# A change to a kernel

A Trainium2 kernel in raw Bass. Each change is traced through the code before it is run; then its result is given, and at the end why.

## The inputs

From the reference program:

~~~python
kernel_name = 'mk_xattn_ffn_d4_seqx_r8_a664a6'
~~~

The reference program's inputs, by name, type and shape:

~~~text
x: float32 [8, 128, 128]
ctx_1024: float32 [8, 128, 128]
mask_Bx1xSxS2_bk0: bool [8, 1, 128, 128]
L0_xattn_Wq: float32 [128, 128]
L0_xattn_Wk: float32 [128, 128]
L0_xattn_Wv: float32 [128, 128]
L0_xattn_Wo: float32 [128, 128]
L0_ffn_Ws: float32 [128, 8]
L0_ffn_bs: float32 [8]
L0_ffn_W1: float32 [8, 128, 512]
L0_ffn_b1: float32 [8, 512]
L0_ffn_W2: float32 [8, 512, 128]
L0_ffn_b2: float32 [8, 128]
L1_xattn_W_q: float32 [128, 128]
L1_xattn_W_k: float32 [128, 128]
L1_xattn_W_v: float32 [128, 128]
L1_xattn_W_proj: float32 [128, 128]
L1_xattn_b_proj: float32 [128]
L1_ffn_w_gate: float32 [384, 128]
L1_ffn_w_up: float32 [384, 128]
L1_ffn_w_down: float32 [128, 384]
L2_xattn_Wq: float32 [128, 128]
L2_xattn_bq: float32 [128]
L2_xattn_Wkv: float32 [128, 256]
L2_xattn_bkv: float32 [256]
L2_xattn_Wo: float32 [128, 128]
L2_xattn_bo: float32 [128]
L2_ffn_centroids: float32 [8, 128]
L2_ffn_ln_g: float32 [8, 128]
L2_ffn_ln_b: float32 [8, 128]
L2_ffn_W1: float32 [8, 128, 512]
L2_ffn_b1: float32 [8, 512]
L2_ffn_W2: float32 [8, 512, 128]
L2_ffn_b2: float32 [8, 128]
L3_xattn_Wq: float32 [16, 128, 8]
L3_xattn_bq: float32 [16, 8]
L3_xattn_Wk: float32 [16, 128, 8]
L3_xattn_bk: float32 [16, 8]
L3_xattn_Wv: float32 [16, 128, 8]
L3_xattn_bv: float32 [16, 8]
L3_xattn_Wo: float32 [128, 128]
L3_xattn_bo: float32 [128]
L3_ffn_routers: float32 [4, 128, 16]
L3_ffn_W1: float32 [16, 128, 512]
L3_ffn_W2: float32 [16, 512, 128]
~~~

## The kernel

This version passes the check below. Parts that the changes do not touch are left out, as marked.

~~~python
import concourse.bass as bass
from concourse import mybir
from contextlib import ExitStack
F32 = mybir.dt.float32
BF16 = mybir.dt.bfloat16
I32 = mybir.dt.int32
U32 = mybir.dt.uint32
U8 = mybir.dt.uint8
ALU = mybir.AluOpType
ACT = mybir.ActivationFunctionType
AX = mybir.AxisListType
P = 128
B = 8
D = 128
H, DH = 16, 8
ROWS = 16
HC = 8
HV = 4
KB = 4
PHASES = 2 * 8 + 3
F = 512
FC = F // P
QF = 384
QC = QF // P
E8, E16 = 8, 16
SB = 32
NS = P // SB
XG = 8
GS = E16 * SB // P
GD = B * P // SB // NS
NB = GD * NS
NG = GS + GD
NG8 = E8 * SB // P + GD
ORDER = [g for n in range(GS) for g in (n, GS + 2 * n, GS + 2 * n + 1)]
ORDER8 = ORDER[0:3 * (E8 * SB // P)] + list(range(GS + 2 * (E8 * SB // P), NG))
CAP = 128
RW = 2 * P + 4
PAD_ID = B * P
# ... lines 39 to 45 stand in the diff
EPS = 1e-5
MAGIC = 1.5 * 2.0 ** 23
OWN = 4096.0
QMAX = 32767.0
WMAX = 7.0
TINY = 1e-12
class Link:
    def __init__(self, sem):
        self.sem, self.n, self.turn = sem, 0, 0
    def __call__(self, eng, ins):
        ins.then_inc(self.sem, 1)
        self.n += 1
        eng.wait_ge(self.sem, self.turn + self.n)
    def enter(self, i, start, per):
        self.at, self.per, self.turn = self.n, per, (i - start) * per
    def leave(self, turns):
        assert self.n - self.at == self.per, (self.n - self.at, self.per)
        self.n, self.turn = self.at + self.per * turns, 0
class Mix:
    def __init__(self, layer, kind, E, nb, before, par, xt, logits, exps, route):
        self.layer, self.kind, self.E, self.nb = layer, kind, E, nb
        self.before, self.par = before, par
        self.xt, self.logits, self.exps, self.route = xt, logits, exps, route
    def stored(self, j, p):
        return 16 * self.par[p] + 8 * (j - p)
    def all_stored(self, p):
        return 16 * (self.par[p] + (self.nb + 1 - p) // 2)
M0 = Mix(0, "gelu", E8, B, 0, (0, 0), 1, 0, 0, None)
M1 = Mix(2, "relu", E8, NG8, B, None, 5, 1, 1, 0)
MC = [Mix(3, "silu", E16, NG, B + NG8 + NG * i, None, 7, 2, 1 + i, 1 + i) for i in range(NT)]
TIE = -(2.0 ** -25)
def build(nc, a, out):
    ctx = ExitStack()
    with ctx:
        def sb(name, shape, dt=F32):
            return ctx.enter_context(nc.sbuf_tensor(name, shape, dt))
        sems = {}
        def S(name):
            if name not in sems:
                sems[name] = ctx.enter_context(nc.semaphore(name))
            return sems[name]
        def due(n):
            return not (isinstance(n, int) and n <= 0)
        x = sb("x", [P, B, D])
        xn = sb("xn", [P, B, D])
        xnT = sb("xnT", [P, B * P])
        ctxT = sb("ctxT", [P, B * P])
        KT = sb("KT", [P, 2, B, P])
        Va = sb("Va", [P, B, H, DH + 1])
        Qa = sb("Qa", [P, 2, P])
        Mp = sb("Mp", [P, H, ROWS])
        rs = sb("rs", [P, H])
        o_sb = sb("o_sb", [P, D])
        oT = sb("oT", [P, P])
        scr = sb("scr", [P, 3 * QC * B * P])
        PT = [scr[:, 0:2048].rearrange("p (c n) -> p c n", c=2), scr[:, 6144:8192].rearrange("p (c n) -> p c n", c=2)]
        QT = scr[:, 2048:4096].rearrange("p (c b q) -> p c b q", c=2, b=B)
        Km = scr[:, 4096:6144].rearrange("p (u c v k) -> p u c v k", u=KB, c=2, v=2)
        hot = scr[:, 4096:8192].bitcast(BF16).rearrange("p (e b s) -> p e b s", e=E8, b=B)
        probs = scr[:, 4096:5120].rearrange("p (b e k) -> p b e k", b=B, e=E8)
        prob1 = probs[:, :, :, 0]
# ... lines 107 to 112 stand in the diff
        craw = scr[:, 0:B * D].rearrange("p (b d) -> p b d", b=B)
        fill = sb("fill", [P, B, P], BF16)
        spareb = fill[:, 0:4, :].rearrange("p b k -> p (b k)")
        unmasked = sb("unmasked", [P, B], BF16)
        eps1 = sb("eps1", [P, B])
        mask8 = sb("mask8", [P, B, P], U8)
        wq = sb("wq", [P, 4, H, ROWS])
        wk = sb("wk", [P, 4, H, ROWS])
        wv = sb("wv", [P, 4, D])
        wo = sb("wo", [P, 4, D])
        bcol = sb("bcol", [P, 8, 2])
        bv = sb("bv", [P, 2, D])
        bo = sb("bo", [P, 3, D])
        ident = sb("ident", [P, P])
        identb = sb("identb", [P, P], BF16)
        tri = sb("tri", [P, P], BF16)
        ones = sb("ones", [P, P])
        onesb = sb("onesb", [P, P], BF16)
        hmask = sb("hmask", [P, HC])
        hmask4 = sb("hmask4", [P, HV])
        hmask2 = sb("hmask2", [P, 2])
        ind = sb("ind", [P, 2, 2, HC * P], BF16)
        half = sb("half", [P, B])
        spare = sb("spare", [P, 1])
        stats = sb("stats", [P, B, 6])
        mv = sb("mv", [P, B, 2])
        rstd = sb("rstd", [P, B])
        big = sb("big", [P, 4 * E8 * F])
        wraw = big[:, 2 * E8 * F:2 * E8 * F + 1280].rearrange("p (n d) -> p n d", n=10)
        wqr = big[:, 2 * E8 * F + 1280:2 * E8 * F + 2432].rearrange("p (n k) -> p n k", n=3)
        W1 = {0: big[:, 0:E8 * F], 2: big[:, 2 * E8 * F:3 * E8 * F], 3: big[:, 0:E16 * F]}
        W2 = {0: big[:, E8 * F:2 * E8 * F], 2: big[:, 3 * E8 * F:4 * E8 * F], 3: big[:, E16 * F:2 * E16 * F]}
        b1r = sb("b1r", [P, E8, F])
        b2r = sb("b2r", [P, E8, D])
        nb1 = sb("nb1", [P, FC + 1, E8])
        nbd = scr[:, 8320:8320 + GD * (FC + 1) * NS].rearrange("p (q c u) -> p q c u", q=GD, c=FC + 1)
        b28 = sb("b28", [E8, D])
        b2p = sb("b2p", [E8, D])
        lnT = sb("lnT", [P, 2, E8])
        b8 = sb("b8", [E8, F])
        e8w = sb("e8w", [E8, 3, D])
        rw = sb("rw", [P, 2, E8])
        rw16 = sb("rw16", [P, NT, E16])
        bs8 = sb("bs8", [P, E8])
        lg = sb("lg", [P, NG * E16])
        lt = sb("lt", [P, NG * E16])
        ohb = sb("ohb", [P, (NG + 1) * E16], BF16)
        r1 = sb("r1", [P, NG])
        wtop = sb("wtop", [P, NG])
        erev = sb("erev", [P, E16])
        c1 = sb("c1", [P, E16])
        blocks = sb("blocks", [P, E16 + 1])
        before = sb("before", [P, E16 + 1])
        own = sb("own", [P, P], BF16)
        slotf = sb("slotf", [P, NG])
        jrow = sb("jrow", [1, NB])
        iot = scr[:, 8448:8448 + P].bitcast(I32)
        iotp = sb("iotp", [P, 1], I32)
        lanes = sb("lanes", [P, P], BF16)
        row = sb("row", [P, 1])
        tiles = sb("tiles", [P, B])
        rowi = sb("rowi", [P, NG], I32)
        groups = sb("groups", [P, NG], BF16)
        far = sb("far", [P, E16])
        blank = sb("blank", [P, 2, NG], BF16)
        jcmp = scr[0:1, 7040:7040 + NB * E16].rearrange("p (j e) -> p j e", j=NB)
        bef = sb("bef", [1, NB])
        be = sb("be", [1, NB], I32)
        lane = sb("lane", [P, NG], BF16)
# ... lines 182 to 196 left out
        kv = sb("kv", [P, len(BITS)], I32)
# ... lines 198 to 201 left out
        cnt = sb("cnt", [P, 1])
        enough = sb("enough", [P, 1], BF16)
# ... lines 204 to 206 left out
        xn2 = scr[:, 2048:3072].rearrange("p (b d) -> p b d", b=B)
        toki = scr[:, 0:B * P].bitcast(I32)
        tokf = scr[:, 1024:1024 + B * P]
        oh = scr[:, 2048:4096].rearrange("p (a t) -> p a t", a=2)
        ohT = scr[0:E8, 1024:1024 + B * P]
# ... lines 212 to 215 left out
        W1d = [KTf[:, 0:2 * F], KTf[:, 2 * F:4 * F], scr[:, 7296:7296 + 2 * F],
# ... lines 217 to 220 left out
        xsg = scr[:, 0:1024].rearrange("p (a d) -> p a d", a=XG)
        ysg = scr[:, 1024:1024 + NG * D].rearrange("p (a d) -> p a d", a=NG)
        yt = scr[:, 3072:4096].rearrange("p (b d) -> p b d", b=B)
        lane1 = scr[:, 4096:4608].bitcast(BF16).rearrange("p (s b) -> p s b", b=B)
        hsg = scr[:, 4608:5632].rearrange("p (a f) -> p a f", a=2)
        hTg = scr[:, 5632:6656].rearrange("p (a f) -> p a f", a=2)
        group1 = scr[:, 6656:6656 + B * NG // 2].bitcast(BF16).rearrange("p (b g) -> p b g", b=B)
        tokg = scr[:, 6720:6720 + B * NG].bitcast(BF16).rearrange("p (b n g) -> p b n g", b=B, n=2)
        rows = scr[:, 0:NG * RW].rearrange("p (g c) -> p g c", g=NG)
        lanen = scr[:, 3120:3888].bitcast(BF16).rearrange("p (s b) -> p s b", b=NG)
        groupn = scr[:, 3888:3960].bitcast(BF16).rearrange("p (b g) -> p b g", b=NG)
        fromg = scr[:, 3960:4104].bitcast(BF16).rearrange("p (b n g) -> p b n g", b=NG, n=2)
        wg = scr[:, 4104:4320].bitcast(BF16).rearrange("p (b g n) -> p b g n", b=NG, n=3)
# ... lines 234 to 255 left out
        QG, QU, QV = (scr[:, QC * B * P * n:QC * B * P * (n + 1)].rearrange("p (c t) -> p c t", c=QC) for n in range(3))
# ... lines 257 to 259 left out
        psum = ctx.enter_context(nc.psum_tensor("psum", [P, 8, 512], F32))
        bank = [psum[:, n, :] for n in range(8)]
# ... lines 262 to 269 left out
        def pair(u):
            return psum[:, u:u + 2, :].rearrange("p a n -> p (a n)")
# ... lines 272 to 294 left out
        def act_xnT(act, m):
            for n in range(2):
                act.wait_ge(S("xnT_ps"), 2 * m + n + 1)
                act.activation(xnT[:, 512 * n:512 * n + 512], bank[n], ACT.Copy).then_inc(S("xnT_copied"), 1)
        def act_attention(act, L):
# ... lines 300 to 312 left out
            def copy_oU(i):
# ... lines 314 to 316 left out
                act.activation(oU[:, :], bank[6], ACT.Copy).then_inc(S("oU_copied"), 1)
            def copy_oT(i):
                act.wait_ge(S("oT_ps"), n0 + i + 1)
                act.activation(oT[:, :], outs(i)[:, 0:P], ACT.Copy).then_inc(S("oT_copied"), 1)
            copies(KT, "k_ps", "k_copied", 4 + L, range(4))
            for n in range(2):
                act.wait_ge(S("xnT_ps"), 2 * XT[L] + n + 1)
                act.activation(xnT[:, 512 * n:512 * n + 512], bank[6 * n], ACT.Copy).then_inc(S("xnT_copied"), 1)
# ... lines 325 to 370 left out
        def dve_attention(dve, link, L):
# ... lines 372 to 408 left out
            if L == 1:
                dve.wait_ge(S("late_copied"), 6)
# ... lines 411 to 419 left out
            for i in range(B + 2):
                if L == 0 and i == B - 1:
                    dve.wait_ge(S("fill_ready"), 1)
                    with nc.allow_low_precision(reason="a maximum of two values that 16 bits hold"):
# ... lines 424 to 467 left out
        def pe_xnT(pe, m, ready, n):
            for b in range(B):
# ... lines 470 to 472 left out
                ins = pe.transpose(bank[b // 4][:, P * (b % 4):P * (b % 4) + P], xn[:, b, :], ident[:, :])
                if b % 4 == 3:
                    ins.then_inc(S("xnT_ps"), 1)
        def pe_attention(pe, L):
            n0 = B * L
            if L == 1:
# ... lines 479 to 481 left out
                pe.wait_ge(S("late_copied"), 1)
# ... lines 483 to 491 left out
            def phase(p, n):
# ... lines 493 to 508 left out
                if scoring:
                    for s in (n, n + 2):
                        rows = slice(32 * s, 32 * s + 32)
                        ins = pe.matmul(bank[2 * c + s // 2][:, 2 * P * n:2 * P * n + 2 * P], QT[rows, c, i, :],
                                        Km[rows, i % KB, c, :, :].rearrange("p v k -> p (v k)"),
# ... lines 514 to 516 left out
                if weighing:
                    for v in range(2):
                        for s in (1 - n, 3 - n):
                            rows = slice(32 * s, 32 * s + 32)
                            k = P * (2 * (1 - n) + v)
                            ins = pe.matmul(bank[WU + s // 2][:, k:k + P], Km[rows, j % KB, d, v, :], Qa[rows, d, :],
# ... lines 523 to 547 left out
            def turn_maxima(i):
# ... lines 549 to 552 left out
                for c in range(2):
                    ins = pe.transpose(bank[7][:, P * c:P * c + P], Mpf[:, P * c:P * c + P], ident[:, :])
# ... lines 555 to 568 left out
            def turn_outputs(i):
# ... lines 570 to 574 left out
                for g in range(4):
                    ins = pe.transpose(turned(i)[:, P * g:P * g + P], oU[:, P * g:P * g + P], ident[:, :])
                ins.then_inc(S("avs_ps"), 1)
            def out_transpose(i):
                pe.wait_ge(S("o_ready"), n0 + i + 1)
                pe.transpose(outs(i)[:, 0:P], o_sb[:, :], ident[:, :]).then_inc(S("oT_ps"), 1)
# ... lines 581 to 584 left out
            def turn(n):
                for b in HALVES[n]:
                    pe.wait_ge(S("xn_ready"), XR[L] + b + 1)
                    ins = pe.transpose(bank[6 * n][:, P * (b % 4):P * (b % 4) + P], xn[:, b, :], ident[:, :])
# ... lines 589 to 677 left out
        def pe_blocks(pe, m, pick):
            n0 = m.before
            w1, w2 = W1[m.layer], W2[m.layer]
            def tokens(j, p):
# ... lines 682 to 684 left out
                pe.transpose(bank[0][:, 0:P], xs[:, p, :], ident[:, :]).then_inc(S("xsT_ps"), 1)
# ... lines 686 to 690 left out
            def transposes(j):
# ... lines 692 to 694 left out
                for c in range(FC):
                    ins = pe.transpose(bank[2][:, P * c:P * c + P], hs[:, P * c:P * c + P], ident[:, :])
# ... lines 697 to 759 left out
                dve.wait_ge(S("y_ps"), n0 + j + 1)
                if due(j - 1):
                    dve.wait_ge(S("combined"), j - 1)
                dve.wait_ge(S("indices"), j + 1)
                dve.tensor_scalar(oh[:, p, :], tokf, idxf[:, bass.ds(j, 1)], rv[:, bass.ds(j, 1)],
                                  ALU.is_equal, ALU.mult)
                dve.tensor_tensor(ys[:, p, :], bank[3][:, 0:D], bias, ALU.add).then_inc(S("y_ready"), 1)
            def step(j, p, ok):
                if ok(-1):
                    copy_hT(j - 1)
                if ok(1):
                    copy_xsT(j + 1, 1 - p)
                if ok(0):
                    hidden(j)
                if ok(-1):
                    outputs(j - 1, 1 - p)
                if 0 <= j < E8 - 4:
                    hots(j + 4)
                if 0 <= j < E8 - 3:
                    chosen(j + 3)
            steps(m.nb, -1, m.nb + 1, step)
        def pe_logits(pe, k, router, E, tiles=range(B)):
            for b in tiles:
                if b % 4 == 0:
                    pe.wait_ge(S("xnT_copied"), 2 * k.xt + b // 4 + 1)
                ins = pe.matmul(bank[4][:, E * b:E * b + E], xnT[:, P * b:P * b + P], router, start=True, stop=True)
            if b == B - 1:
                ins.then_inc(S("logits"), 1)
        def pe_counts(pe, k, E):
            pe.wait_ge(S("onehot"), k.route + 1)
            pe_prefix(pe, E, own_marked=True).then_inc(S("counts"), 1)
        def pe_prefix(pe, E, own_marked=False):
            pe.matmul(bank[5][:, 0:B * E], tri[:, :], ohb[:, 0:B * E], start=True, stop=False)
            if own_marked:
                pe.matmul(bank[5][:, 0:B * E], own[:, :], ohb[:, 0:B * E], start=False, stop=False)
            for b in range(B - 1):
                n = B - 1 - b
                pe.matmul(bank[5][:, E * b + E:B * E].rearrange("p (b e) -> p b e", b=n), onesb[:, :],
                          ohb[:, E * b:E * b + E].unsqueeze(1).to_broadcast([P, n, E]),
                          start=False, stop=b == B - 2)
            for b in range(B):
                ins = pe.matmul(bank[5][:, 256:256 + E], onesb[:, :], ohb[:, E * b:E * b + E],
                                start=b == 0, stop=b == B - 1)
            return ins
        def dve_softmax(dve, link, k, E, bias=None):
            v = lambda t: t[:, 0:B * E].rearrange("p (b e) -> p b e", b=B)
            dve.wait_ge(S("logits"), k.logits + 1)
            if bias is None:
                link(dve, dve.tensor_copy(lg[:, 0:B * E], bank[4][:, 0:B * E]))
            else:
                link(dve, dve.tensor_tensor(v(lg), v(bank[4]), bias.unsqueeze(1).to_broadcast([P, B, E]), ALU.add))
            link(dve, dve.tensor_reduce(r1[:, 0:B].unsqueeze(2), v(lg), AX.X, ALU.max))
            dve.tensor_tensor(v(lg), v(lg), r1[:, 0:B].unsqueeze(2).to_broadcast([P, B, E]), ALU.subtract
                              ).then_inc(S("logits_shifted"), 1)
            dve.wait_ge(S("logits_exp"), k.exps + 1)
            link(dve, dve.tensor_reduce(r1[:, 0:B].unsqueeze(2), v(lt), AX.X, ALU.add))
            link(dve, dve.reciprocal(r1[:, 0:B], r1[:, 0:B]))
            r1w = r1[:, 0:B].unsqueeze(2).to_broadcast([P, B, E]).unsqueeze(3).to_broadcast([P, B, E, ROWS])
            return dve.tensor_tensor(probs, v(lt).unsqueeze(3).to_broadcast([P, B, E, ROWS]), r1w, ALU.mult)
        def act_softmax(act, k, E):
            act.wait_ge(S("logits_shifted"), k.exps + 1)
            act.activation(lt[:, 0:B * E], lg[:, 0:B * E], ACT.Exp).then_inc(S("logits_exp"), 1)
        def pe_choice(pe):
            pe_xnT(pe, 1, "xn_ready", B)
            unread(pe, 5, 3)
            pe_logits(pe, M0, rw[:, 0, :], E8)
            pe_later_weights(pe)
            pe.wait_ge(S("probs"), 1)
            for b in range(B):
                ins = pe.transpose(bank[6 + b // 4][:, P * (b % 4):P * (b % 4) + P],
                                   probs[:, b, :, :].rearrange("p e k -> p (e k)"), ident[:, :])
            ins.then_inc(S("probsT"), 1)
            pe.wait_ge(S("fill_ready"), 2)
            pe.wait_ge(S("late_copied"), 2)
            for b in range(B):
                ins = pe.matmul(bank[2 + b // 4][:, P * (b % 4):P * (b % 4) + P], fill[:, b, :], identb[:, :], start=True, stop=True)
            ins.then_inc(S("late_ps"), 1)
            pe.wait_ge(S("tokens_numbered"), 2)
            pe.wait_ge(S("late_copied"), 5)
            for r in range(len(BITS)):
                pe.wait_ge(S("enough"), r + 1)
                pe.matmul(bank[4 + r % 2][:, 400 + r:401 + r], same[:, :], enough[:, :], start=True, stop=True
                          ).then_inc(S("digit_ps"), 1)
                if r + 1 < len(BITS):
                    unread(pe, 0, 4)
            pe.wait_ge(S("pick_step"), 1)
            pe.transpose(bank[4][:, P:2 * P], low.bitcast(F32).to_broadcast([P, P]), ident[:, :]
                         ).then_inc(S("pick_ps"), 1)
            pe.wait_ge(S("late_copied"), 6)
            pe.wait_ge(S("pick_step"), 2)
            pe_prefix(pe, E16).then_inc(S("pick_ps"), 1)
            pe.wait_ge(S("tokens_numbered"), 3)
            def pick(e):
                pe.wait_ge(S("pick_step"), e + 3)
                if e > 1:
                    pe.wait_ge(S("indices"), e - 1)
                for b in range(B):
                    ins = pe.matmul(bank[5 - e % 2][:, 320 + 5 * e:325 + 5 * e], hot[:, e, b, :], tv[:, e, b, :],
                                    start=b == 0, stop=b == B - 1)
                ins.then_inc(S("pick_ps"), 1)
            for e in range(3):
                pick(e)
                if e > 0:
                    unread(pe, 3, 4 * e)
            pe.wait_ge(S("sums_clear"), 1)
            pe_blocks(pe, M0, pick)
# ... lines 866 to 872 stand in the diff
                last = dve.tensor_scalar(kvm[:, r:r + 1], kv[:, r + 1:r + 2], -2.0 ** BITS[r], None, ALU.add)
            link(dve, last)
            rows = psum[:, 6:8, :].rearrange("p a n -> p (a n)")
# ... lines 876 to 884 stand in the diff
                test(r, limit)
                if r > 0:
                    link(dve, dve.scalar_tensor_tensor(lowf[:, 0:1], digit(r - 1), -2.0 ** BITS[r - 1], lowf[:, 0:1], ALU.add, ALU.add))
                link(dve, dve.tensor_tensor(lowf[:, 1:2], lowf[:, 0:1], kvm[:, r:r + 1], ALU.add))
                dve.wait_ge(S("digit_ps"), r + 1)
                link(dve, dve.tensor_tensor(cand, digit(r), lowf[:, 1:2], ALU.add))
                limit = cand
            r = WHOLE
            test(r, cand)
            link(dve, dve.scalar_tensor_tensor(lowf[:, 0:1], digit(r - 1), -2.0 ** BITS[r - 1], lowf[:, 0:1], ALU.add, ALU.add))
            link(dve, dve.tensor_scalar(lowf[:, 1:2], lowf[:, 0:1], -2.0 ** BITS[r], None, ALU.add))
            dve.wait_ge(S("digit_ps"), r + 1)
            link(dve, dve.tensor_tensor(low, digit(r), lowf[:, 1:2], ALU.add))
            link(dve, dve.tensor_tensor(cand, low, kv[:, r + 1:r + 2], ALU.bitwise_or))
            for r in range(WHOLE + 1, len(BITS)):
                test(r, cand)
                if r + 1 < len(BITS):
                    link(dve, dve.tensor_tensor(base, low, kv[:, r + 1:r + 2], ALU.bitwise_or))
                dve.wait_ge(S("digit_ps"), r + 1)
                link(dve, dve.tensor_scalar(delta, digit(r), -2.0 ** BITS[r], None, ALU.add))
                if r + 1 < len(BITS):
                    link(dve, dve.tensor_tensor(cand, base, delta, ALU.bitwise_or))
                    link(dve, dve.tensor_tensor(low, low, delta, ALU.bitwise_or))
                else:
                    dve.tensor_tensor(low, low, delta, ALU.bitwise_or).then_inc(S("pick_step"), 1)
            dve.memset(psum[:, 6:8, :], 0.0).then_inc(S("sums_clear"), 1)
            over = ohb[:, 0:B * E16].rearrange("p (b g e) -> p b g e", b=B, g=2)
            dve.wait_ge(S("pick_ps"), 1)
            limits = bank[4][:, P:2 * P].rearrange("p (e k) -> p e k", e=E8)[:, :, 0].unsqueeze(1).to_broadcast([P, B, E8])
            dve.tensor_tensor(over[:, :, 0, :], prob1, limits, ALU.is_gt)
            dve.tensor_tensor(over[:, :, 1, :], prob1, limits, ALU.is_equal).then_inc(S("pick_step"), 1)
            dve.wait_ge(S("pick_ps"), 2)
            ahead = bank[5][:, 0:P].rearrange("p (b g e) -> p b g e", b=B, g=2)
            link(dve, dve.tensor_scalar(c1[:, 0:E8], bank[5][:, 256:256 + E8], -1.0, float(CAP), ALU.mult, ALU.add))
            need = c1[:, 0:E8].unsqueeze(1).to_broadcast([P, B, E8])
            dve.tensor_tensor(ties[:, 0], ahead[:, :, 1, :], need, ALU.min)
            link(dve, dve.tensor_tensor(ties[:, 1], ahead[:, :, 1, :], need, ALU.is_lt))
            dve.tensor_tensor(ties[:, 1], ties[:, 1], over[:, :, 1, :], ALU.mult)
            link(dve, dve.scalar_tensor_tensor(ties[:, 0], ties[:, 0], 2.0 * P, ahead[:, :, 0, :], ALU.add, ALU.add))
            link(dve, dve.tensor_tensor(ties[:, 1], ties[:, 1], over[:, :, 0, :], ALU.add))
            link(dve, dve.scalar_tensor_tensor(ties[:, 2], ties[:, 1], -2.0 * P, ties[:, 0], ALU.mult, ALU.add))
            def hots(e):
                for b in range(B):
                    ins = dve.tensor_scalar(hot[:, e, b, :], lanes[:, :], ties[:, 2, b, e:e + 1], None, ALU.is_equal)
                ins.then_inc(S("pick_step"), 1)
            def chosen(e):
                c = bank[5 - e % 2][:, 320 + 5 * e:325 + 5 * e]
                dve.wait_ge(S("pick_ps"), e + 3)
                dve.tensor_reduce(idxf[:, e:e + 1], c[:, 0:2], AX.X, ALU.add)
                dve.tensor_reduce(rv[:, e:e + 1], c[:, 2:5], AX.X, ALU.add)
                dve.tensor_scalar(idx[:, e:e + 1], c[:, 0:1], c[:, 1:2], None, ALU.add).then_inc(S("indices"), 1)
            dve.wait_ge(S("tokens_numbered"), 3)
            for e in range(4):
                hots(e)
                if e > 0:
                    chosen(e - 1)
            dve_blocks(dve, link, M0, hots, chosen)
            dve.wait_ge(S("combined"), M0.nb)
            def add(n):
                xv = x[:, 4 * n:4 * n + 4, :].rearrange("p b d -> p (b d)")
                dve.tensor_tensor(xv, xv, bank[6 + n], ALU.add).then_inc(S("x_combined"), 1)
                dve.wait_ge(S("x_combined"), n + 1)
            sum_and_normalise(dve, link, XL[1], add)
        def pool_choice(pool, link):
            def gather(j):
                p = j % 2
                if due(j - 1):
                    pool.wait_ge(S("xsT_ps"), j - 1)
                pool.indirect_dma_start(xs[:, p, :], None, xn_d[:, :], bass.IndirectOffsetOnAxis(idx[:, j:j + 1], 0)
                                        ).then_inc(S(f"gathered{p}"), 16)
            pool.wait_ge(S("fill_ready"), 2)
            link(pool, pool.tensor_scalar(eps1[:, :], unmasked[:, :], -2.0 ** 20, EPS, ALU.mult, ALU.add))
            link(pool, pool.iota(toki, [[1, B * P]], 0, 0))
            pool.tensor_copy(tokf, toki).then_inc(S("tokens_numbered"), 1)
            pool.tensor_copy(same.rearrange("p (e k) -> p e k", e=HC), hmask[:, :].unsqueeze(2).to_broadcast([P, HC, ROWS])
                             ).then_inc(S("tokens_numbered"), 1)
            pool.tensor_scalar(tv[:, :, :, 0], blank[:, 0, 0:B].unsqueeze(1).to_broadcast([P, E8, B]), float(B * P), None,
                               ALU.subtract)
            pool.tensor_copy(tv[:, :, :, 1], row[:, 0:1].unsqueeze(2).to_broadcast([P, E8, B]))
            pool.wait_ge(S("probs"), 1)
            p = prob1.rearrange("p b e -> p e b")
            link(pool, pool.tensor_copy(tv[:, :, :, 2], p))
            link(pool, pool.tensor_tensor(prest, p, tv[:, :, :, 2], ALU.subtract))
            link(pool, pool.tensor_copy(tv[:, :, :, 3], prest))
            link(pool, pool.tensor_tensor(prest, prest, tv[:, :, :, 3], ALU.subtract))
            pool.tensor_copy(tv[:, :, :, 4], prest).then_inc(S("tokens_numbered"), 1)
            pool.wait_ge(S("xn_stored"), 16)
            for j in range(B):
                pool.wait_ge(S("indices"), j + 1)
                gather(j)
        def dve_quantised_weights(dve, link):
            v = wqr[:, :, :].rearrange("p n (k i) -> p (n k) i", i=32)
            wide = lambda t: t[:, :].unsqueeze(2).to_broadcast([P, 36, 32])
            flat = wqr[:, :, :].rearrange("p n k -> p (n k)")
            dve.wait_ge(S("ld_wqr"), 48)
            link(dve, dve.tensor_reduce(wsc[:, :].unsqueeze(2), v, AX.X, ALU.max, apply_absolute_value=True))
            link(dve, dve.tensor_scalar(wsc[:, :], wsc[:, :], 1.0 / WMAX, TINY, ALU.mult, ALU.max))
            link(dve, dve.reciprocal(wrc[:, :], wsc[:, :]))
            link(dve, dve.tensor_tensor(v, v, wide(wrc), ALU.mult))
            link(dve, dve.tensor_scalar(flat, flat, WMAX, -WMAX - 1.0, ALU.min, ALU.max))
            link(dve, dve.tensor_scalar(flat, flat, MAGIC, MAGIC, ALU.add, ALU.subtract))
            dve.tensor_tensor(v, v, wide(wsc), ALU.mult).then_inc(S("wq4"), 1)
        def pe_later_weights(pe):
            pe.wait_ge(S("ld_wt"), 64)
            for n in range(4):
                ins = pe.transpose(bank[2][:, P * n:P * n + P], wraw[:, 6 + n, :], ident[:, :])
            ins.then_inc(S("late_ps"), 1)
            pe.wait_ge(S("ld_e8w"), 48)
            for n in range(3):
                ins = pe.transpose(bank[3][:, E8 * n:E8 * n + E8], e8w[:, n, :], ident[0:E8, 0:E8])
            ins.then_inc(S("late_ps"), 1)
            pe.wait_ge(S("wq4"), 1)
            pe.wait_ge(S("xnT_copied"), 4)
            for n in range(3):
                for t in range(QC):
                    ins = pe.transpose(bank[[0, 1, 5][n]][:, P * t:P * t + P], wqr[:, n, P * t:P * t + P], ident[:, :])
                ins.then_inc(S("late_ps"), 1)
        def act_later_weights(act):
            act.wait_ge(S("late_ps"), 1)
            for n, dst in enumerate((wq[:, 1, :, 0:DH], wk[:, 1, :, 0:DH])):
                act.activation(dst, bank[2][:, P * n:P * n + P].rearrange("p (h d) -> p h d", h=H), ACT.Copy)
            act.activation(wv[:, 1, :], bank[2][:, 2 * P:3 * P], ACT.Copy)
            act.activation(wo[:, 1, :], bank[2][:, 3 * P:4 * P], ACT.Copy).then_inc(S("late_copied"), 1)
            act.wait_ge(S("late_ps"), 2)
            act.activation(lnT[:, :, :].rearrange("p n e -> p (n e)"), bank[3][:, 0:2 * E8], ACT.Copy)
            act.activation(nb1[:, FC, :], bank[3][:, 0:E8], ACT.Copy)
            act.activation(rw[:, 1, :], bank[3][:, 2 * E8:3 * E8], ACT.Copy).then_inc(S("late_copied"), 1)
            for n in range(3):
# ... lines 1013 to 1018 stand in the diff
            return qs[:, k, :] if k < 3 else qo[:, k - 3, :]
        def dve_scale(dve, link, k, unit=None):
            if unit is not None:
                link(dve, dve.tensor_scalar(am[:, 4:5], unit, 1.0 / QMAX, None, ALU.mult))
            dst = scale_of(k)
            dve.wait_ge(S("max_all_ps"), k + 1)
            link(dve, dve.tensor_reduce(am[:, 5:6], bank[7][:, 0:P], AX.X, ALU.max))
            by = 1.0 / QMAX if unit is None else am[:, 4:5]
            link(dve, dve.tensor_scalar(dst[:, 0:1], am[:, 5:6], by, TINY, ALU.mult, ALU.max))
            ins = dve.reciprocal(dst[:, 1:2], dst[:, 0:1])
            if unit is not None:
                link(dve, ins)
                ins = dve.tensor_scalar(dst[:, 1:2], dst[:, 1:2], unit, None, ALU.mult)
            ins.then_inc(S("q_scale"), 1)
            dve.wait_ge(S("q_scale"), k + 1)
            return dst
        def pe_scale(pe, k):
            pe.wait_ge(S("row_max"), k + 1)
            pe.matmul(bank[7][:, 0:P], am[:, 6:7].to_broadcast([P, P]), ident[:, :], start=True, stop=True
                      ).then_inc(S("max_all_ps"), 1)
        def dve_quantised(dve, link):
            dve.memset(magic, MAGIC)
            dve.memset(unmagic, -MAGIC)
            dve.wait_ge(S("xn_ready"), 32)
            dve.tensor_reduce(am[:, 6:7], xn[:, :, :].rearrange("p b d -> p (b d)"), AX.X, ALU.max,
                              apply_absolute_value=True).then_inc(S("row_max"), 1)
            qx = dve_scale(dve, link, 0)
            h0, h1 = xnT[:, 0:512], xnT[:, 512:1024]
            dve.wait_ge(S("xnT_ps"), 7)
            link(dve, dve.tensor_scalar(h0, bank[0], qx[:, 1:2], MAGIC, ALU.mult, ALU.add))
            dve.tensor_scalar(h0, h0, MAGIC, None, ALU.subtract).then_inc(S("xnT_copied"), 1)
            dve.wait_ge(S("act_scaled"), 1)
            dve.tensor_scalar(h1, h1, MAGIC, None, ALU.subtract).then_inc(S("xnT_copied"), 1)
            def row_max_products(which):
                for n in range(6):
                    dve.wait_ge(S("gu_ps"), 6 * which + n + 1)
                    c, k, h = GU[n] if which == 0 else GU[n // 2 + 3 * (n % 2)]
                    last = dve.tensor_reduce(rs[:, n:n + 1], bank[k], AX.X, ALU.max, apply_absolute_value=True)
                link(dve, last)
                dve.tensor_reduce(am[:, 6:7], rs[:, 0:6], AX.X, ALU.max).then_inc(S("row_max"), 1)
            row_max_products(0)
            qg = dve_scale(dve, link, 1, qx[:, 0:1])
            dve.tensor_scalar(QG[:, 0, :].rearrange("p (h n) -> p h n", h=2), psum[:, PAIRS[0], :], qg[:, 1:2], MAGIC,
                              ALU.mult, ALU.add).then_inc(S("gate_taken"), 1)
            dve.wait_ge(S("gate_taken"), 1)
            dve.tensor_scalar(QG[:, 0, :], QG[:, 0, :], MAGIC, None, ALU.subtract).then_inc(S("gate_taken"), 1)
            row_max_products(1)
            qu = dve_scale(dve, link, 2, qx[:, 0:1])
            for c in range(QC):
                v = QV[:, c, :]
                dve.wait_ge(S("gate_scaled"), c + 1)
                link(dve, dve.scalar_tensor_tensor(v, v, 65535.0, QG[:, c, :], ALU.min, ALU.mult))
                last = dve.tensor_reduce(rs[:, c:c + 1], v, AX.X, ALU.max, apply_absolute_value=True)
            link(dve, last)
            dve.tensor_reduce(am[:, 6:7], rs[:, 0:QC], AX.X, ALU.max).then_inc(S("row_max"), 1)
            link(dve, dve.tensor_scalar(rs[:, 8:9], qg[:, 0:1], 2.0 ** -16, None, ALU.mult))
            qv = dve_scale(dve, link, 3, rs[:, 8:9])
            for c in range(QC):
                v = QV[:, c, :]
                if c == 0:
                    link(dve, dve.tensor_scalar(v, v, qv[:, 1:2], MAGIC, ALU.mult, ALU.add))
                else:
                    dve.wait_ge(S("act_scaled"), c + 1)
                dve.wait_ge(S("up_whole"), c + 1)
                ins = dve.scalar_tensor_tensor(v, v, MAGIC, QU[:, c, :], ALU.subtract, ALU.mult)
                link(dve, ins)
                last = dve.tensor_reduce(rs[:, c:c + 1], v, AX.X, ALU.max, apply_absolute_value=True)
            link(dve, last)
# ... lines 1087 to 1098 left out
        def act_quantised(act):
# ... lines 1100 to 1107 left out
            for c in range(1, QC):
                act.activation(QG[:, c, :].rearrange("p (h n) -> p h n", h=2), psum[:, PAIRS[c], :], ACT.Identity,
# ... lines 1110 to 1122 left out
            for c in range(QC):
                act.activation(QU[:, c, :].rearrange("p (h n) -> p h n", h=2), psum[:, PAIRS[c], :], ACT.Identity,
# ... lines 1125 to 1127 left out
            act.activation(b1rows, bank[6][0:E8, :], ACT.Copy).then_inc(S("b1_copied"), 1)
            act.wait_ge(S("b1_folded_ps"), 2)
            act.activation(nb1[:, 0:FC, :], b1p, ACT.Copy, scale=-1.0)
            act.wait_ge(S("b1z_clear"), 1)
            act.activation(b1z[:, :, :, E8 - 1], b1p, ACT.Copy).then_inc(S("b1_copied"), 1)
# ... lines 1133 to 1142 left out
            act.activation(b2p[:, :], bank[6][0:E8, P:P + D], ACT.Copy).then_inc(S("b2_folded"), 1)
# ... lines 1144 to 1155 left out
        def pe_quantised(pe):
            def fold_b1_rows():
                y = bank[6][0:E8, :]
                pe.matmul(y, ident[0:E8, 0:E8], b8[:, :], start=True, stop=False)
# ... lines 1160 to 1164 left out
            def turn_b1():
                pe.wait_ge(S("b1_copied"), 1)
                for c in range(FC):
                    ins = pe.matmul(bank[6][:, E8 * c:E8 * c + E8], b1rows[:, P * c:P * c + P], ident[0:E8, 0:E8],
                                    start=True, stop=True)
                ins.then_inc(S("b1_folded_ps"), 1)
            def fold_b2(experts):
                y = bank[6][0:E8, P:P + D]
                for e in experts:
                    if e == 0:
                        pe.wait_ge(S("b1_copied"), 2)
                        pe.matmul(y, ident[0:E8, 0:E8], b28[:, :], start=True, stop=False, skip_group_check=True)
# ... lines 1177 to 1191 left out
            pe.wait_ge(S("late_copied"), 5)
# ... lines 1193 to 1267 left out
        def sp_rows(sp, li):
            for g in range(NG):
                sp.wait_ge(S("y_ready"), chain_group(li, g) + 1)
                sp.dma_start(rows_to[li][P * g:P * g + P, :], rows[:, g, :]).then_inc(S("rows_stored"), 16)
        def act_stage(act, li, d):
# ... lines 1273 to 1277 left out
            for u, e in enumerate(staged_experts(mybir.EngineType.Activation, li, d)):
                ins = act.activation(W2d[d % len(W2d)][:, F * u:F * u + F], W2[k.layer][:, bass.ds(e * F, F)], ACT.Copy)
# ... lines 1280 to 1293 left out
        def act_routed(act):
            act_xnT(act, M1.xt)
            for n in range(2):
                act.wait_ge(S("ohT_ps"), n + 1)
                act.activation(ohT[:, 512 * n:512 * n + 512], bank[6 + n][0:E8, :], ACT.Copy).then_inc(S("ohT_copied"), 1)
            for n, dst in enumerate((hs, hT)):
                act.wait_ge(S("bias_ps"), n + 1)
                act.activation(dst[:, :], bank[6 + n], ACT.Copy).then_inc(S("bias_copied"), 1)
            act.wait_ge(S("ld_e2"), 16 * (1 + FC))
            def hidden(g):
# ... lines 1304 to 1307 left out
                act.activation(hsg[:, g % 2, :], bank[1 + g % 2], ACT.Copy).then_inc(S("h_ready"), 1)
            def outputs(g):
                act.wait_ge(S("y_ps"), chain_group(-1, g) + 1)
                act.activation(ysg[:, g, :], bank[[5, 7][g % 2]][:, 0:D], ACT.Copy).then_inc(S("y_ready"), 1)
            act_steps(act, -1, hidden, outputs)
        def act_layer(act, li):
# ... lines 1314 to 1328 left out
            def outputs(g):
# ... lines 1330 to 1332 left out
                act.activation(rows[:, g, 0:D], bank[[5, 7][g % 2]][:, 0:D], ACT.Copy,
# ... lines 1334 to 1370 left out
        def pool_layer(pool, link, li):
# ... lines 1372 to 1382 left out
            def gather(g):
# ... lines 1384 to 1386 left out
                pool.indirect_dma_start(rows[:, g, :], None, rows_from[li][:, :],
                                        bass.IndirectOffsetOnAxis(rowi[:, q:q + 1], 0)
                                        ).then_inc(S(f"rows_in{g % XG}"), 16)
            def numbers(g0):
                for g in range(g0, g0 + 4):
                    pool.wait_ge(S(f"rows_in{g % XG}"), rows_in(li, g))
                link(pool, pool.tensor_copy(tok[:, g0:g0 + 4], rows[:, g0:g0 + 4, 2 * D]))
            def scatter(g):
                pool.wait_ge(S("y_ready"), chain_group(li, g) + 1)
                pool.indirect_dma_start(out.rearrange("b p d -> (b p) d"), bass.IndirectOffsetOnAxis(tok[:, g:g + 1], 0),
                                        rows[:, g, 0:D], None, bounds_check=B * P - 1, oob_is_err=False
# ... lines 1398 to 1418 left out
            link(pool, pool.tensor_scalar(padded[:, :], rows[:, :, 2 * D], PAD_ID - 0.5, 100.0, ALU.is_ge, ALU.mult))
# ... lines 1420 to 1422 left out
        def dve_slots(dve, link, nt, E, rank, totals):
# ... lines 1424 to 1431 left out
            link(dve, dve.scalar_tensor_tensor(v(lg), v(rank), OWN + SB, over(c1), ALU.is_ge, ALU.mult))
# ... lines 1433 to 1529 left out
        def dve_choose(dve, link, li, part, tiles):
# ... lines 1531 to 1543 left out
            link(dve, dve.scalar_tensor_tensor(cut(ranked), cut(lg), TIE, reversed_ids, ALU.is_ge, ALU.mult))
            link(dve, dve.tensor_reduce(best.unsqueeze(2), cut(ranked), AX.X, ALU.max))
            return dve.scalar_tensor_tensor(cut(ohb), wide, E16 + 0.5, cut(ranked), ALU.min, ALU.is_equal)
        def dve_layer(dve, link, li):
# ... lines 1548 to 1567 left out
            def sum_output(g):
                dve.wait_ge(S("y_ps"), chain_group(li, g) + 1)
                dve.scalar_tensor_tensor(rows[:, g, 0:D], bank[[5, 7][g % 2]][:, 0:D], wslot[:, ORDER[g]:ORDER[g] + 1],
                                         rows[:, g, D:2 * D], ALU.mult, ALU.add).then_inc(S("y_ready"), 1)
# ... lines 1572 to 1593 left out
            with nc.allow_low_precision(reason="the sum of two whole numbers, written as a row's number"):
# ... lines 1595 to 1642 left out
        def pe_turn_hidden(pe, li, g):
# ... lines 1644 to 1647 left out
            for c in range(FC):
                ins = pe.transpose(bank[[3, 6][g % 2]][:, P * c:P * c + P], hsg[:, g % 2, P * c:P * c + P], ident[:, :])
# ... lines 1650 to 1666 left out
        def pe_tokens(pe, li, g, buffer):
            pe.wait_ge(S(f"rows_in{g % XG}"), rows_in(li, g))
            pe.wait_ge(S("xsT_copied"), chain_group(li, g))
            pe.transpose(bank[0][:, 0:P], buffer, ident[:, :]).then_inc(S("xsT_ps"), 1)
        def pe_routed(pe):
            k = M1
            for n in range(2):
                for b in range(4 * n, 4 * n + 4):
# ... lines 1675 to 1677 left out
                    ins = pe.transpose(bank[n][:, P * (b % 4):P * (b % 4) + P], xn[:, b, :], ident[:, :])
# ... lines 1679 to 1718 left out
        def pe_layer(pe, li):
# ... lines 1720 to 1722 left out
            def turn_rows(g):
                n = chain_group(li, g)
                pe.wait_ge(S("y_ready"), n + 1)
                pe.transpose(bank[[5, 7][g % 2]][:, P:2 * P], rows[:, g, 0:D], ident[:, :]).then_inc(S("yT_ps"), 1)
# ... lines 1727 to 1734 left out
            if li == 0:
                for n in range(2):
                    for b in range(4 * n, 4 * n + 4):
                        pe.wait_ge(S("xn_ready"), 8 * B + b + 1)
                        ins = pe.transpose(bank[n][:, P * (b % 4):P * (b % 4) + P], xn[:, b, :], ident[:, :])
# ... lines 1740 to 1775 left out
            pe_tokens(pe, li, 0, rows[:, 0, 0:D])
            for t in range(NG + 1):
# ... lines 1778 to 1781 left out
                if t + 1 < NG:
                    pe_tokens(pe, li, t + 1, rows[:, t + 1, 0:D])
# ... lines 1784 to 1887 left out
        def _(pool):
# ... lines 1889 to 1894 left out
            link(pool, pool.memset(ident[:, :], 0.0))
            pool.affine_select(out=ident[:, :], in_=ident[:, :], compare_op=ALU.not_equal, fill=1.0,
# ... lines 1897 to 1910 left out
            link(pool, pool.affine_select(out=hmask[:, :], in_=hmask[:, :], compare_op=ALU.is_ge, fill=0.0, base=0,
                                          pattern=[[-ROWS, HC]], channel_multiplier=1))
            link(pool, pool.affine_select(out=hmask[:, :], in_=hmask[:, :], compare_op=ALU.is_ge, fill=0.0,
                                          base=ROWS - 1, pattern=[[ROWS, HC]], channel_multiplier=-1))
# ... lines 1915 to 1917 left out
            pool.tensor_copy(identb[:, :], ident[:, :]).then_inc(S("consts"), 1)
# ... lines 1919 to 1922 left out
            pool.iota(iotp[:, :], [[0, 1]], 0, 1)
# ... lines 1924 to 1929 left out
            pool.tensor_copy(row[:, :], iotp[:, :])
            pool_attention(pool, 0, range(KB))
            pool.tensor_scalar(blank[:, 0, :], iot[:, 0:NG], float(P), float(B * P), ALU.mult, ALU.add)
            pool.tensor_copy(blank[:, 1, :], iotp[:, 0:1].to_broadcast([P, NG]))
# ... lines 1934 to 1977 left out
        def _(act):
# ... lines 1979 to 1981 left out
            for n in range(2):
                act.wait_ge(S("ctx_ps"), n + 1)
                act.activation(ctxT[:, 512 * n:512 * n + 512], bank[n], ACT.Copy).then_inc(S("ctx_copied"), 1)
            act.wait_ge(S("bcol_ps"), 1)
            act.activation(bcol[:, :, :].rearrange("p n c -> p (n c)"), bank[2][:, 0:16], ACT.Copy
# ... lines 1987 to 2025 left out
        def _(pe):
            pe.wait_ge(S("ident_ready"), 1)
            pe.wait_ge(S("ld_ctx"), 16)
            for b in range(B):
                ins = pe.transpose(bank[b // 4][:, P * (b % 4):P * (b % 4) + P], craw[:, b, :], ident[:, :])
# ... lines 2031 to 2034 left out
            pe.transpose(bank[2][:, 0:2 * 8], brow[:, :, :].rearrange("p h r -> p (h r)"), ident[0:2 * 8, 0:2 * 8]
# ... lines 2036 to 2076 left out
~~~

## The check

Each version is built for the chip and then run in the instruction-level simulator with its race detector on. The run must end, and the outputs must be finite and agree with the reference within bounds. A version can fail by a data race, a semaphore race, a deadlock, NaN or inf, wrong values, a read of memory that it has not written, or a refusal by the build. The simulator fills memory that was never written with NaN and refuses most reads of bytes that still belong to an earlier tile.

## Change 1, to the kernel above

~~~diff
--- before.py
+++ after.py
@@ -39,7 +39,8 @@
 OLD = [B, NG, NG, NG]
 FIRST = NG - 3
 NT = 4
-BITS = [26, 22, 18, 14, 10, 6, 2, 0]
+BITS = [26, 22, 18, 16, 12, 8, 4, 0]
+SHORT = 3
 WHOLE = 5
 FILL = -(2.0 ** 100)
 SCALE = float(DH) ** -0.5
@@ -107,6 +108,7 @@
         same = scr[:, 9152:9216].bitcast(BF16)
         above = scr[:, 8192:8704].bitcast(BF16)
         tv = scr[:, 8704:8704 + E8 * B * 5 // 2].bitcast(BF16).rearrange("p (e b n) -> p e b n", e=E8, b=B)
+        upper = scr[:, 6144:6656].bitcast(BF16)
         prest = scr[:, 8896:8896 + B * E8].rearrange("p (e b) -> p e b", e=E8)
         ties = scr[:, 8960:8960 + 3 * B * E8].rearrange("p (n b e) -> p n b e", n=3, b=B)
         brow = scr[0:2 * 8, 4096:4096 + P].rearrange("p (h r) -> p h r", h=HC)
@@ -866,7 +868,7 @@
         def dve_choice(dve, link):
             dve_softmax(dve, link, M0, E8, bs8[:, :]).then_inc(S("probs"), 1)
             for r, bit in enumerate(BITS):
-                dve.tensor_scalar(kv[:, r:r + 1], iotp[:, :], ROWS - 1 if r + 1 < len(BITS) else 3, bit,
+                dve.tensor_scalar(kv[:, r:r + 1], iotp[:, :], 3 if r == SHORT else ROWS - 1, bit,
                                   ALU.bitwise_and, ALU.logical_shift_left)
             link(dve, dve.memset(lowf[:, 0:1], 0.0))
             for r in range(WHOLE):
@@ -876,9 +878,11 @@
             digit = lambda r: bank[4 + r % 2][:, 400 + r:401 + r]
             dve.wait_ge(S("probsT"), 1)
             def test(r, limit):
-                link(dve, dve.tensor_scalar(above, rows, limit.bitcast(F32), None, ALU.is_ge, ALU.add,
+                if 0 < r <= SHORT:
+                    dve.wait_ge(S("upper_ready"), 1)
+                link(dve, dve.tensor_scalar(above, upper if 0 < r <= SHORT else rows, limit.bitcast(F32), None, ALU.is_ge, ALU.add,
                                             accum_out=cnt[:, :]))
-                dve.tensor_scalar(enough[:, :], cnt[:, :], CAP - 0.5, 0.25 if r + 1 == len(BITS) else 2.0 ** BITS[r],
+                dve.tensor_scalar(enough[:, :], cnt[:, :], CAP - 0.5, 2.0 ** (BITS[r] - 2 if r == SHORT else BITS[r]),
                                   ALU.is_ge, ALU.mult).then_inc(S("enough"), 1)
             limit = kv[:, 0:1]
             for r in range(WHOLE):
@@ -1013,6 +1017,9 @@
                 act.wait_ge(S("late_ps"), n + 3)
                 act.activation(wqT[:, n, :], bank[[0, 1, 5][n]][:, 0:QF], ACT.Copy).then_inc(S("late_copied"), 1)
         def act_keep(act):
+            act.wait_ge(S("probsT"), 1)
+            act.activation(upper, psum[:, 6:8, :].rearrange("p a n -> p (a n)").bitcast(BF16).rearrange(
+                "p (n two) -> p n two", two=2)[:, :, 1], ACT.Copy).then_inc(S("upper_ready"), 1)
             act.wait_ge(S("late_ps"), 6)
             act.activation(keepT[:, :, :], psum[:, 2:4, :].rearrange("p a (b q) -> p (a b) q", b=4), ACT.Copy, scale=-1.0 / FILL, bias=1.0).then_inc(S("late_copied"), 1)
         def scale_of(k):
~~~

### Trace

1. The diff, in order.
   - `BITS` becomes `[26, 22, 18, 16, 12, 8, 4, 0]`, still eight entries. `SHORT = 3` is new.
   - `upper = scr[:, 6144:6656].bitcast(BF16)` is a new name for 1024 bf16 values per partition. It allocates nothing.
   - The `kv` masks use 3 at round 3 and 15 elsewhere.
   - `test` waits on `upper_ready` and reads `upper` in rounds 1, 2 and 3. The weight in `enough` becomes `2^(16-2)` at round 3.
   - `act_keep` gains a wait on `probsT`, an ACT copy from PSUM banks 6 and 7 to `upper`, and one increment of `upper_ready`.

2. Do the digits still cover every bit? Rounds 0 to 2 cover bits 26-29, 22-25 and 18-21. Round 3 covers 16-17. Rounds 4 to 7 cover 12-15, 8-11, 4-7 and 0-3. A probability is at most 1.0, or 0x3F800000, so nothing lies above bit 29. There is no gap and no overlap.

3. Does the short round count correctly? Lane k of an expert's 16 tests `(k & 3) << 16`, so each of the four values appears four times. With v values passing, `same` sums 4v lanes of `2^14`, which is `v * 2^16`. The code subtracts `2.0 ** BITS[r]`, leaving `(v-1) * 2^16`, the digit wanted. In round 7, sixteen distinct values now carry weight `2^0`; v passes sum to v, less 1. The old special case of 0.25 at the last round has gone, along with its mask of 3. The weights are powers of two, exact in the bf16 `enough`.

4. Does float arithmetic still hold the candidates? `WHOLE` stays 5. Round 4 makes the candidate for round 5, a multiple of `2^8` below `2^30`, so 22 significant bits. `kvm[:, 4]` is `kv[:, 5] - 2^12`, which is exact. At round 5, `low` is `digit(5) + lowf[:, 1:2]`, again a multiple of `2^8`. The former split needed 24 bits at that place, so the new one is easier. Rounds 6 and 7 join their digits with `bitwise_or` on disjoint bits: `delta` is a multiple of 16 below 256, then below 16. The arithmetic closes.

5. May rounds 1 to 3 compare only the upper half-word? Their limits are multiples of `2^22`, `2^18` and `2^16`, so the low 16 bits are zero. For nonnegative floats, x ≥ limit exactly when x with its low half cleared is ≥ limit. Index 1 of each little-endian pair is the upper half. An ACT copy of a bf16 value to bf16 changes nothing, so it truncates rather than rounds. Round 4 has limits with bits below 16, and `0 < r <= SHORT` sends it back to `rows`. The counts agree with a full comparison.

6. Are the operands legal? The Trainium skill's PSUM page allows ScalarE to read any dtype at a multiple of its element size, and reports a bf16 read at a 2-byte offset as correct. The source is 1024 elements at step 2, covering 4 KiB across banks 6 and 7. The next line's read of `psum[:, 2:4, :]` also spans two banks. The destination is SBUF, 1024 bf16 in 512 float columns. In `test`, input and output are both 1024 wide; the scalar stays F32 and `cnt` stays F32.

7. Who else holds columns 6144 to 6656?
   - `PT[1]` begins at 6144 and belongs to attention. PE's layer 0 reads of it precede `pe_choice` on PE. The skill says matmuls complete in program order, so `probsT` follows them.
   - `probs` ends at 5120, `Km` at 6144, `tokf` at 2048, `oh` at 4096. `above` starts at 8192 and `tv` at 8704.
   - `hot[:, 4]` starts at 4096 + 4 * 512 = 6144 and coincides exactly with `upper`. Is it written too soon? The prologue makes `hots(0)` to `hots(3)`, ending at 6144. `hots(4)` comes in step j = 0 of `dve_blocks`, after all rounds. DVE has by then passed `upper_ready` and the `link` of test 3, so both ACT's write and DVE's reads are over.
   - `keepT` and some other views have left-out definitions; nothing printed places them here.

8. Is `upper` written before it is read? ACT increments `upper_ready` on the copy itself. Test 1 waits for 1 first, and tests 2 and 3 find it already 1. The printed code has one producer and no clear. Test 0 uses `rows` and does not wait.

9. Can the new waits close a cycle? PE raises `probsT` after `probs` and after the `late_ps` increments up to 5. The last of those waits on `wq4`, so it is produced before DVE reaches the tests. ACT's copy waits only for `probsT`. DVE's test 1 waits for ACT, and ACT at that point needs nothing from `enough` or `pick_step` in any printed line. The next ACT wait, `late_ps` 6, comes from PE before its digit loop and needs `fill_ready` and `late_copied` 2, which precede this. The call sites in ACT are left out. PE needs `late_copied` 6 before the second pick step, so `act_keep` ran before the blocks already.

10. Does anything overwrite banks 6 and 7 during ACT's read? DVE's `memset(psum[:, 6:8, :], 0.0)` follows round 7, hence follows `upper_ready`. PE's digit matmuls go to banks 4 and 5, and its late matmuls to 2 and 3. No writer is loose.

11. Do ACT and DVE meet in those banks? Test 0 reads `rows`, banks 6 and 7, after `probsT`. ACT reads the same banks after the same semaphore, and `if 0 < r <= SHORT` puts no wait before test 0. The reads can overlap. The skill states that two engines on one bank and quadrant at once raise `PSUM_COLLISION`, reads against reads included, so on silicon this is a genuine hazard. For the check, both accesses are reads of settled bytes: neither result depends on order, and a detector that looks for a conflicting write finds none. Whether its bank rule also counts two reads is not settled by the printed code. This remains the one open risk.

12. Weighing. The radix change, short digit, half-word comparison, overlay on `hot[:, 4]` and semaphore counts all close. The riskiest new access is ACT's read of banks 6 and 7 beside DVE's test 0. Against writers it is closed by the `probsT` wait and by the `upper_ready` wait ahead of the memset; against the other reader nothing orders it. If the version fails, a bank conflict there is the first candidate. As two reads with no write between them, it is expected to get through the simulator, so the forecast is a pass with moderate confidence.

Verdict before the run: it passes the check (chance of passing: 64 in 100).

### Result

The version failed with a data race.

~~~text
PsumBankConflict: PSUM bank conflict (core 0): Activation READ(psum) and the earlier DVE READ(psum) both use PSUM bank 6, partitions 0-31, and nothing orders them: the earlier instruction is DVE instruction #144 and engine Activation is only synchronized with DVE instructions through #129.
Prior Instruction I-3892 : DVE TensorScalarPtr wait:S[probsT]>=1 out=[dt.bfloat16@scr_set+16384:[[18432, 128], [1, 1024]], dt.float32@cnt_set:[[1, 128], [1, 1]]] in=[dt.float32@psum_set+3072:[[4096, 128], [1, 1024]], dt.float32@kv_set:[[8, 128], [1, 1]]] op0=AluOpType.is_ge reverse0=False op1=AluOpType.add reverse1=False apply_transpose=False is_tensor_scalar_addr=False is_scalar_tensor_tensor=False is_tensor_tensor_scan=False negate_second_output=False  update:S[dve_step]++1
Current Instruction I-1106 : ACT Activation wait:S[probsT]>=1 out=[dt.bfloat16@scr_set+12288:[[18432, 128], [1, 1024]]] in=[dt.bfloat16@psum_set+6145:[[8192, 128], [2, 1024]], 0, 1, 0] func=ActivationFunctionType.Copy  update:S[upper_ready]++1
~~~

## Trying a fix

Step 11 found it: the DVE `TensorScalarPtr` (I-3892, instruction #144) is test 0, the Activation (I-1106) is the `upper` copy, and both wait only for `probsT`. A repair can order these bank 6 and 7 reads; extending `test`'s `upper_ready` wait to round 0 suffices.

~~~diff
--- before.py
+++ after.py
@@ -879,5 +879,5 @@
             dve.wait_ge(S("probsT"), 1)
             def test(r, limit):
-                if 0 < r <= SHORT:
+                if r <= SHORT:
                     dve.wait_ge(S("upper_ready"), 1)
                 link(dve, dve.tensor_scalar(above, upper if 0 < r <= SHORT else rows, limit.bitcast(F32), None, ALU.is_ge, ALU.add,
~~~

Test 0 now starts after the copy's increment, and the later tests and the `memset` follow in DVE order, so both banks are covered. The copy needs `probsT` and nothing from `enough`, so no printed cycle appears, and no count changes. The open risk is a left-out view such as `keepT`, which ACT writes next: if it shared columns with `upper`, a race could now show. A pass is likelier than not. Chance of passing: 83 in 100.

The patched version passed the check.

The run confirms that one `upper_ready` wait before test 0 orders the two reads; the patched version was not run on a chip. It cures the fault and keeps the half-word comparison. The overlap of test 0 with the copy is given up. Having ACT wait for `enough` 1 before the copy would also order them, by placing the copy after test 0; that version was not run. The forecast's worry over `keepT` guessed at left-out lines, and no race there appeared.

## Why change 1 failed

The rule is in the message and in the Trainium skill's PSUM page: any two of TensorE, ScalarE and VectorE on one bank and quadrant at once collide, reads with reads included. The conflict is over the bank, not the bytes.

Before the change, `act_keep` read only banks 2 and 3, so in the printed lines DVE had banks 6 and 7 to itself from `probsT` to the `memset`.

A chip would be harmed whenever the reads overlap: the skill reports status 1004 and mostly wrong data for colliding readers. That overlap was not run on a chip here.

The trace in hindsight. Step 11 found the pair and the rule, called it a hazard on silicon and an open risk, then discounted it for the check: "a detector that looks for a conflicting write finds none". That the checker wants a write was assumed. The PSUM page includes two readers in its collision rule, so `probsT` raised once and awaited by both engines, with no further wait before test 0, was enough to forecast a failure. Step 12 repeated the error by forecasting a pass because no write lies between the two reads.

Step 10 is sound for writers only. Step 9 says PE raises `probsT` after `late_ps` increments "up to 5"; the printed order in `pe_later_weights` gives 1 + 1 + 3 = 5, so that count holds. The bit coverage, half-word and `hot[:, 4]` arguments agree with the code and with the patched version, which keeps all three parts and passes.

To carry over. When a change gives a second engine a read or a write of a PSUM bank, find the semaphore that orders it against every other engine's access to that bank and quadrant, reads included. Two engines released by the same increment are not ordered against each other by it.
